# A change to a kernel

A Trainium2 kernel in raw Bass. Each change is traced through the code before it is run; then its result is given, and at the end why.

## The inputs

The reference program's inputs, by name, type and shape:

~~~text
L0_attn_x: float32 [8, 512, 256]
L0_attn_ln_w: float32 [2, 256]
L0_attn_ln_b: float32 [2, 256]
L0_attn_in_proj_w: float32 [2, 1160, 256]
L0_attn_conv_w: float32 [2, 640, 4]
L0_attn_conv_b: float32 [2, 640]
L0_attn_dt_bias: float32 [2, 8]
L0_attn_A_log: float32 [2, 8]
L0_attn_D: float32 [2, 8]
L0_attn_rms_w: float32 [2, 512]
L0_attn_out_proj_w: float32 [2, 256, 512]
L0_ffn_gate_w: float32 [256, 8]
L0_ffn_gate_b: float32 [8]
L0_ffn_w1: float32 [8, 256, 2048]
L0_ffn_b1: float32 [8, 2048]
L0_ffn_w2: float32 [8, 1024, 256]
L0_ffn_b2: float32 [8, 256]
~~~

## The kernel

This version passes the check below. Parts that the changes do not touch are left out, as marked.

~~~python
from contextlib import ExitStack
import concourse.bass as bass
from concourse import mybir
F32 = mybir.dt.float32
F16 = mybir.dt.float16
I32 = mybir.dt.int32
U32 = mybir.dt.uint32
ALU = mybir.AluOpType
ACT = mybir.ActivationFunctionType
AX = mybir.AxisListType
P = 128
NB, T, D = 8, 512, 256
NK = T // P
KD = D // P
NH, HD, DS = 8, 64, 64
DI = NH * HD
NCT = DI // P
NC = NCT + 1
TAPS = 4
DPROJ = 2 * DI + 2 * DS + NH
OX, OBC, ODT = DI, 2 * DI, 2 * DI + 2 * DS
EPS = 1e-5
NE, FF = 8, 1024
NF = FF // P
NTOK = NB * T
NTILE = NTOK // P
W1N, W2N = KD * 2 * FF, NF * D
WEX = W1N + W2N
S1, S2 = 16.0, 32.0
SG = 1.0 / S1
PASSES = ((0, 0), (0, 1), (1, 0))
QROWS = NTOK + P
DUMMY = NE * QROWS
WB = 3
NJ = (2 * NTOK) // P + NE - 1
NJ += -NJ % WB
NJT = NJ + WB
LG = NK
PLAIN = ["dt", "c4", "c0", "c1", "c2", "c3", "z0", "z1", "z2", "ln0", "ln1", "z3"]
WITH3 = ["dt", "c4", "c0", "c1", "c2", "c3", "t0", "t1", "z0", "lg", "z1", "z2", "rk", "ln0", "ln1", "z3"]
FIRST = ["ln0", "ln1"] + PLAIN[:-3] + ["ln0n", "ln1n", "z3"]
ONLY3 = ["t0", "t1", "lg", "rk"]
LAST_HB = 109
USES = {"a0": -1, "a1": 1, "o0": 2, "a2": 3, "o1": 4, "a3": 5, "o2": 6, "o3": 8}
CONV_ORDER = ["c4", "c0", "c1", "c2", "c3"]
MAMBA_UNITS = 2 * NB
NCOUNT_Z = 2 * (NK - 1)
def at_least(eng, sem, count):
    if isinstance(count, int) and count <= 0:
        return
    eng.wait_ge(sem, count)
class Chain:
    def __init__(self, eng, sem, per, unit):
        self.eng, self.sem, self.base, self.per, self.n = eng, sem, per * unit, per, 0
    def link(self, ins):
        self.n += 1
        ins.then_inc(self.sem, 1)
        self.eng.wait_ge(self.sem, self.base + self.n)
    def close(self):
        assert self.n == self.per, (self.n, self.per)
def quarter(n):
    a, b = n * WEX // 4, (n + 1) * WEX // 4
    cuts = [a, W1N, b] if a < W1N < b else [a, b]
    return [(u, v, S1 if v <= W1N else S2) for u, v in zip(cuts, cuts[1:])]
class Step:
    def __init__(self, u, half, layer, parity, fills, half_base, first=False, last=False, s3=False):
        self.u, self.h, self.layer, self.q = u, half, layer, parity
        self.fills, self.hb = fills, half_base
        self.first, self.last, self.s3 = first, last, s3
        self.epilogue = isinstance(u, int) and u >= MAMBA_UNITS
        self.next_layer = 1 if (layer == 1 or (isinstance(u, int) and u == NB - 1)) else 0
    def fill(self, name):
        p = self.fills.index(name)
        return p % 2, self.hb + p // 2
class Chunk:
    def __init__(self, st, k):
        ahead = 1 if k == NK else 0
        self.k, self.u = k % NK, st.u + ahead
        self.q = (st.q + ahead) % 2
        self.kq, self.n = k % 2, NK * self.u + self.k
        self.layer = st.next_layer if ahead else st.layer
        self.u6, self.st = (NCOUNT_Z * self.u), st
    def use(self, kind):
        off = USES[f"{kind}{self.k}"]
        if isinstance(self.u, int):
            if self.u == 0 and off < 0:
                off = 0
            if self.u == MAMBA_UNITS - 1 and off == 8:
                off = 7
        return 8 * self.u + off
# ... lines 91 to 105 left out
def build(nc, x, w_in, conv_w, conv_b, ln_w, ln_b, dt_bias, a_log, d_skip, rms_w, w_out,
          gate_w, gate_b, w_exp, b1, b2, out):
    h1 = nc.dram_tensor("h1", [NB, T, D], F32, kind="Internal").ap()
    hx = nc.dram_tensor("hx", [NB, T, D], F32, kind="Internal").ap()
    x1_rows = nc.dram_tensor("x1_rows", [NTOK, D], F32, kind="Internal").ap()
    queue = nc.dram_tensor("queue", [DUMMY + 4 * P, D], F32, kind="Internal").ap()
    answer = nc.dram_tensor("answer", [NJ * P, D], F32, kind="Internal").ap()
    ctx = ExitStack()
    with ctx:
        def sb(name, shape, dt=F32):
            return ctx.enter_context(nc.sbuf_tensor(name, shape, dt))
        def sem(name):
            return ctx.enter_context(nc.semaphore(name))
# ... lines 119 to 135 left out
        ARENA = 50400
        arena = sb("arena", [P, ARENA])
# ... lines 138 to 208 left out
        w_split = carve(2, 2, WEX, dt=F16)
        b1a, b1v = carve(NE, 2 * NF), carve(NE, NF)
        b2a = carve(NE, D)
        xq = carve(WB, D)
        xh, xl = carve(WB, KD, P, dt=F16), carve(WB, KD, P, dt=F16)
        sg = carve(2, 4, P)
        glu = carve(2, 4 * P)
        acth, actl = carve(WB, NF, P, dt=F16), carve(WB, NF, P, dt=F16)
        yt = carve(WB, D)
        cnt, moved = carve(NE), carve(NE - 1)
# ... lines 219 to 233 left out
        pa = [ctx.enter_context(nc.psum_tensor(f"pa{i}", [P, T], F32)) for i in range(2)]
        pe_ = [ctx.enter_context(nc.psum_tensor(f"pe{i}", [P, T], F32)) for i in range(2)]
        pt = ctx.enter_context(nc.psum_tensor("pt", [P, T], F32))
        pm = ctx.enter_context(nc.psum_tensor("pm", [P, T], F32))
        py = ctx.enter_context(nc.psum_tensor("py", [P, T], F32))
        pz = ctx.enter_context(nc.psum_tensor("pz", [P, T], F32))
        CBT, BTR, CS = pm[:, 0:P], pm[:, P:P + DS], pm[:, P + DS:P + DS + 3 * NH]
        OUT = pm[:, T - D:T]
# ... lines 242 to 291 left out
        w_have = sem("w_have")
        bias_in = sem("bias_in")
        xh_ready, x_done = sem("xh_ready"), sem("x_done")
        high0 = sem("high0")
        c_glu = sem("c_glu")
        high_w = sem("high_w")
        uf_ready, ul_ready = sem("uf_ready"), sem("ul_ready")
# ... lines 299 to 314 left out
        N_PARAMS = 16
        N_CONSTS = 1
        GATE, VALUE = [pe_[0], pe_[1]], [pa[0], pa[1]]
        def rows(dram, b):
            return dram[b].rearrange("(k p) d -> p k d", p=P)
        def over_p(ap, k=None):
            return ap.unsqueeze(2).to_broadcast([ap.shape[0], NH, HD])
        block = ctx.enter_context(nc.Block())
        @block.sync
        def _(sp):
            def turned(v):
                if v == 0:
                    return 1, 1
                return 0, 1 + 6 * v if v <= 10 else 69 + 8 * (v - 11)
            def load_hln(w):
                q = w % 2
                if w >= 2:
                    bank, fills = turned(w - 2)
                    sp.wait_ge(a_full[bank], fills)
                if w < NB:
                    sp.dma_start(hln[:, q], rows(x, w)).then_inc(hln_in[q], 16)
                else:
                    b = min(w - NB, NB - 1)
                    sp.wait_ge(stored[b % 2], 16 * (b // 2 + 1) + 16)
                    sp.dma_start(hln[:, q], rows(h1, b)).then_inc(hln_in[q], 16)
            load_hln(0)
            n_params = [0]
            def param(dst, src):
                sp.dma_start(dst, src).then_inc(params, 16)
                n_params[0] += 1
# ... lines 345 to 393 left out
            def load_rows(i, r):
                row = sp.value_load(plan_i[0:1, bass.ds(WB * i + r, 1)], min_val=0, max_val=DUMMY + (WB - 1) * P)
                sp.dma_start(xq[:, r % WB], queue[bass.ds(row, P), :]).then_inc(xq_in[r % WB], 16)
            for r in range(WB):
                load_rows(0, r)
            sp.dma_start(b1a, b1).then_inc(bias_in, 16)
            sp.dma_start(b2a, b2.unsqueeze(0).to_broadcast([P, NE, D])).then_inc(bias_in, 16)
            with sp.Fori(0, NJ // WB) as i:
                for r in range(WB):
# ... lines 403 to 408 left out
            def load_back(i, q):
                sp.dma_start(back[:, q], x1_rows[bass.ds((2 * i + q) * T, T), :].rearrange(
                    "(k p) d -> p k d", p=P)).then_inc(x1_back[q], 16)
            def store_out(i, q):
                sp.wait_ge(f_out, 2 * i + (q + 1))
                sp.sem_inc(hop, 1)
                sp.dma_start(out[bass.ds((2 * i + q) * T, T), :].rearrange("(k p) d -> p k d", p=P),
                             fin[:, q]).then_inc(out_done[q], 16)
# ... lines 417 to 429 left out
        def _(pe):
            def fill(st, name, product):
                bank, before = st.fill(name)
                at_least(pe, a_free[bank], before)
                product(pa[bank]).then_inc(a_full[bank], 1)
            def s1_fill(st, name):
# ... lines 436 to 438 left out
                if name[:2] == "ln":
                    d, ahead = int(name[2]), not (st.u == -1 and len(name) == 3) if isinstance(st.u, int) else True
                    w, wq = (st.u + 2, st.q) if ahead else (0, 0)
                    if d == 0:
                        pe.wait_ge(ln_done, w + 1)
                    def go(bank):
                        for k in range(NK):
                            ins = pe.transpose(bank[:, k * P:(k + 1) * P], hln[:, wq, k, d * P:(d + 1) * P], ident[:, :])
                        return ins
                elif name == "dt":
                    pe.wait_ge(ul_ready, KD * (v + 1))
                    if isinstance(v, int) and v == 0:
                        pe.wait_ge(prepared, 1)
                    if isinstance(v, int) and v == NB:
                        pe.wait_ge(late_w, 1)
                    def go(bank):
                        for k in range(NK):
                            for n, (d, (a, b)) in enumerate(passes):
                                ins = pe.matmul(bank[:, k * NH:(k + 1) * NH], uT[:, vq, a, d, k * P:(k + 1) * P],
                                                win[:, l, b, d, ODT:ODT + NH], start=(n == 0), stop=(n == len(passes) - 1))
                        return ins
                elif name[0] == "c":
                    c = int(name[1])
                    def go(bank):
                        for n, (d, (a, b)) in enumerate(passes):
                            ins = pe.matmul(bank[:, :], win[:, l, b, d, OX + c * P:OX + (c + 1) * P], uT[:, vq, a, d, :],
                                            start=(n == 0), stop=(n == len(passes) - 1))
                        return ins
                else:
                    k = int(name[1])
                    def go(bank):
                        for n, (d, (a, b)) in enumerate(passes):
                            ins = pe.matmul(bank[:, :], uT[:, vq, a, d, k * P:(k + 1) * P], win[:, l, b, d, 0:DI],
                                            start=(n == 0), stop=(n == len(passes) - 1))
                        return ins
# ... lines 474 to 480 left out
                    def go(bank):
                        for k in range(NK):
                            ins = pe.transpose(bank[:, k * P:(k + 1) * P], x1b[:, w_q, k, d * P:(d + 1) * P], ident[:, :])
                        return ins
# ... lines 485 to 488 left out
                    def go(bank):
                        for k in range(NK):
                            for d in range(KD):
                                ins = pe.matmul(bank[:, k * NE:(k + 1) * NE], x1T[:, d, k * P:(k + 1) * P],
                                                gw[:, d, :], start=(d == 0), stop=(d == KD - 1))
                        return ins
                else:
                    pe.wait_ge(oh_ready, st.u - NB)
                    def go(bank):
                        pe.matmul(bank[:, 0:NK * NE], tri_lt[:, :], oh.rearrange("p k e -> p (k e)"), start=True, stop=True)
                        return pe.matmul(bank[:, NK * NE:2 * NK * NE], ones[:, :], oh.rearrange("p k e -> p (k e)"),
                                         start=True, stop=True)
                fill(st, name, go)
            def do_fills(st, names):
                for n in names:
                    if n in ONLY3:
                        s3_fill(st, n)
                    else:
                        s1_fill(st, n)
# ... lines 508 to 528 left out
            def chunk_z(c):
                pe.wait_ge(z_free, c.u6 + 2 * c.k - 1)
                pe.matmul(pz[:, :], cT[0:DS, c.q, c.k * P:(c.k + 1) * P],
                          state[0:DS, (c.k - 1) % 2].rearrange("p h d -> p (h d)"),
                          start=True, stop=True).then_inc(z_full, 1)
# ... lines 534 to 547 left out
            def chunk_c(c):
                pe.wait_ge(g_ready, c.n + 1)
                pe.wait_ge(pt_free, c.use("o"))
                gk = g[:, c.kq].rearrange("p h d -> p (h d)")
                for t in range(NCT):
                    ins = pe.transpose(pt[:, t * P:(t + 1) * P], gk[:, t * P:(t + 1) * P], ident[:, :])
                ins.then_inc(pt_full, 1)
            def chunk_d(c):
                pe.wait_ge(pt_free, c.use("o") + 1)
                pe.wait_ge(pm_free, c.use("o"))
                passes = [(t, ab) for t in range(NCT) for ab in PASSES]
                for n, (t, (a, b)) in enumerate(passes):
                    ins = pe.matmul(OUT, gT[:, c.kq, a, t, :], wout[:, c.layer, b, t, :],
                                    start=(n == 0), stop=(n == len(passes) - 1))
                ins.then_inc(pm_full, 1)
# ... lines 563 to 594 left out
            def prologue(st):
                do_fills(st, FIRST[:-1])
                chunk_a(Chunk(st, NK))
                do_fills(st, FIRST[-1:])
            pe.wait_ge(consts, N_CONSTS)
            schedule(pe, body, prologue, lambda st: do_fills(st, ONLY3))
            def part(p, hl, first, n):
                return w_split[:, bass.ds(p, 1), hl, first:first + n].rearrange("p a b -> p (a b)")
            def parities(i):
                v = pe.value_load(plan_i[0:1, bass.ds(i + 2 * NJT, 1)], min_val=0, max_val=15)
                return [v % 2, (v // 2) % 2, (v // 4) % 2, v // 8], v % 8
            def turn(i, r):
                b = r % WB
                pe.wait_ge(xq_in[b], 16 * (i + (r // WB + 1)))
                at_least(pe, x_done, WB * i + r)
                for d in range(KD):
                    ins = pe.transpose(pt[:, d * P:(d + 1) * P], xq[:, b, d * P:(d + 1) * P], ident[:, :])
                ins.then_inc(f_t_full, 1)
            def hidden(i, r, p):
                j = WB * i + r
                pe.wait_ge(x_done, j + 1)
                pe.sem_inc(hop, 1)
                with pe.If(p < 1):
                    products(j, r, 0)
                with pe.Else():
                    products(j, r, 1)
# ... lines 621 to 634 left out
            def result(i, r, p):
                b = r % WB
                pe.wait_ge(o_ready, WB * i + (r + 1))
                for half in range(2):
                    pe.wait_ge(act_done, 2 * (WB * i + r) + half + 1)
                    passes = [(hl, a, f) for f in range(4 * half, 4 * half + 4) for hl, a in ((0, acth), (0, actl), (1, acth))]
                    for n, (hl, a, f) in enumerate(passes):
                        ins = pe.matmul(py[:, 0:D], a[:, b, f, :], part(p, hl, W1N + f * D, D),
                                        start=(half == 0 and n == 0), stop=(half == 1 and n == len(passes) - 1))
                ins.then_inc(o_full, 1)
            turn(0, 0)
# ... lines 646 to 653 left out
            def tiles(i, p, buffer):
                for r in range(WB):
                    if buffer is None:
                        hidden(i, r, p[r])
                    else:
                        pe.wait_ge(x_done, WB * i + (r + 1))
                        products(WB * i + r, r, buffer)
                    turn(i, r + 1)
                    result(i - 1 if r == 0 else i, (r - 1) % WB, p[(r - 1) % 4])
            with pe.Fori(1, NJ // WB) as i:
# ... lines 664 to 666 left out
                with pe.Else():
                    with pe.If(three >= 7):
                        tiles(i, p, 1)
                    with pe.Else():
                        tiles(i, p, None)
                    pe.sem_inc(hop, 1)
            p, _ = parities(NJ // WB)
            result(NJ // WB - 1, WB - 1, p[3])
        @block.scalar
        def _(act_e):
            e = act_e
            def wait_fill(st, name):
                bank, before = st.fill(name)
                e.wait_ge(a_full[bank], before + 1)
                return bank, before
            def ln_out(st, name):
                bank, _ = wait_fill(st, name)
                d, ahead = int(name[2]), not (st.u == -1 and len(name) == 3) if isinstance(st.u, int) else True
                w, wq = (st.u + 2, st.q) if ahead else (0, 0)
                e.sem_inc(hop, 1)
                for dst in (uT[:, wq, 0, d, :], uf[:, d, :]):
                    ins = e.activation(dst, pa[bank][:, :], ACT.Identity,
                                       scale=lnw[:, bass.ds(w, 1), d], bias=lnb[:, bass.ds(w, 1), d])
                ins.then_inc(a_free[bank], 1)
            def spread(st, k):
                q, m = (st.q + k // NK) % 2, 4 * st.u + k
                at_least(e, seg_full, 2 * (m - 1))
                if k == NK:
                    e.wait_ge(a_ready, st.u + 2)
                for h in range(NH):
                    ins = e.activation(tri_a[:, k % 2, h], tri_le[:, :], ACT.Copy, scale=a_s[:, q, k % NK, h:h + 1])
                ins.then_inc(tri_ready, 1)
            def conv_first(st, c):
                idx = CONV_ORDER.index(c)
                l, m, mq = st.next_layer, 5 * (st.u + 1) + idx, (1 - st.q + idx) % 2
                bank, _ = wait_fill(st, c)
                at_least(e, xc_done, m - 1)
                ct = int(c[1])
                e.activation(acc[:, mq], pa[bank][:, :], ACT.Identity, scale=cw[:, l, ct, TAPS - 1:TAPS],
                             bias=cb[:, l, ct:ct + 1]).then_inc(acc_init, 1)
            def conv_tanh(st, c):
                idx = CONV_ORDER.index(c)
                mq = (1 - st.q + idx) % 2
                bank, before = st.fill(c)
                e.wait_ge(a_free[bank], before + 1)
                e.activation(th[:, mq], acc[:, mq], ACT.Tanh).then_inc(tanh_ready, 1)
            def z_tanh(st, k):
                bank, _ = wait_fill(st, f"z{k}")
                if k >= 2:
                    b2_, before = st.fill(f"z{k - 2}")
                    e.wait_ge(a_free[b2_], before + 1)
                e.activation(zt[:, k % 2], pa[bank][:, :], ACT.Tanh, scale=0.5 / S1).then_inc(zt_ready, 1)
            def softplus(st):
                v = st.u + 1
                e.wait_ge(sp_in, v + 1)
                e.activation(e1, nab, ACT.Exp).then_inc(c_act, 1)
                e.wait_ge(c_act, v + 1)
                e.activation(l1, e1, ACT.Ln, bias=1.0).then_inc(sp_ln, 1)
# ... lines 725 to 737 left out
            def chunk_c(c):
                q, n, kq = c.q, c.n, c.kq
                e.wait_ge(pt_full, c.use("o") + 1)
                e.activation(gT[:, kq, 0].rearrange("p c t -> p (c t)"), pt[:, :], ACT.Copy, scale=SG).then_inc(gh_ready, 1)
                e.wait_ge(g_ready, n + 1)
                at_least(e, ss_ready, n)
                e.activation(junk, g[:, kq].rearrange("p h d -> p (h d)"), ACT.Square,
                             accum_out=ss[:, q, c.k:c.k + 1]).then_inc(ss_ready, 1)
            def chunk_d(c):
                if c.k == 0:
                    e.wait_ge(stored[c.q], 16 * c.st.h + 16)
                e.wait_ge(pm_full, c.use("o") + 1)
                e.activation(ob[:, c.q, c.k, :], OUT, ACT.Copy, scale=1.0 / S2).then_inc(pm_free, 1)
            def x1_out(st, d):
                bank, _ = wait_fill(st, f"t{d}")
                e.activation(x1T[:, d, :], pa[bank][:, :], ACT.Copy).then_inc(a_free[bank], 1)
            def gap_exp(st):
                e.wait_ge(gap_ready, st.u - NB)
                e.activation(p2, gap, ACT.Exp).then_inc(p2_ready, 1)
            def high_parts(n):
                if n == 0:
                    e.wait_ge(w_raw_in, 64)
                for a, b, scale in quarter(n):
                    ins = e.activation(w_split[:, 0, 0, a:b], w_raw[:, a:b], ACT.Copy, scale=scale)
                ins.then_inc(high0, 1)
# ... lines 763 to 826 left out
                for c, then in zip(CONV_ORDER, CONV_ORDER[1:]):
                    conv_first(st, then)
                    conv_tanh(st, c)
                z_tanh(st, 0)
                conv_tanh(st, CONV_ORDER[-1])
                z_tanh(st, 1)
                z_tanh(st, 2)
                spread(st, NK)
                ln_out(st, "ln0n")
                ln_out(st, "ln1n")
                chunk_a(Chunk(st, NK))
                z_tanh(st, NK - 1)
                spread(st, NK + 1)
            def epilogue(st):
                x1_out(st, 0)
                x1_out(st, 1)
                gap_exp(st)
            e.wait_ge(params, 16 * N_PARAMS)
            e.activation(aneg, aneg, ACT.Exp).then_inc(c_prep, 1)
            def high_weights(l):
                e.activation(win[:, l, 0], win_raw[:, l], ACT.Copy, scale=S1).then_inc(high_w, 1)
                e.wait_ge(c_prep, 3 + l)
                e.activation(wout[:, l, 0], wout_raw[l], ACT.Copy).then_inc(high_w, 1)
            high_weights(0)
            e.wait_ge(prepared, 1)
            schedule(e, body, prologue, epilogue)
            def rows_out(i, r):
                ex_ = e.value_load(plan_i[0:1, bass.ds(WB * i + (r + NJT), 1)], min_val=0, max_val=NE - 1)
                e.wait_ge(w_have, ex_ + 1)
                e.wait_ge(f_t_full, WB * i + (r + 1))
                e.activation(xh[:, r % WB].rearrange("p d t -> p (d t)"), pt[:, 0:KD * P], ACT.Copy).then_inc(xh_ready, 1)
            def tile(i, r):
                j = WB * i + r
                ex_ = e.value_load(plan_i[0:1, bass.ds(WB * i + (r + NJT), 1)], min_val=0, max_val=NE - 1)
                for half in range(2):
                    e.wait_ge(f_full[2 * half], j + 1)
                    at_least(e, act_done, 2 * j - 1 + half)
                    e.sem_inc(hop, 1)
                    for f in range(4):
                        ff = NF + 4 * half + f
                        ins = e.activation(sg[:, half, f, :], GATE[half][:, f * P:(f + 1) * P], ACT.Silu,
                                           bias=b1a[:, bass.ds(ex_, 1), ff], scale=1.0 / S1)
                    ins.then_inc(silu_done[half], 1)
                rows_out(i, r + 1)
            e.wait_ge(plan_done, 1)
            e.wait_ge(bias_in, 32)
            rows_out(0, 0)
            for r in range(WB):
                tile(0, r)
            with e.Fori(1, NJ // WB) as i:
                for r in range(WB):
                    tile(i, r)
            with e.Fori(0, NB // 2) as i:
                for q in range(2):
                    e.wait_ge(f_var, 2 * i + (q + 1))
                    e.activation(fsd[:, q], fve[:, q], ACT.Sqrt).then_inc(f_rs, 1)
        @block.vector
        def _(dve):
            def ln_stats(w, hw, wq):
                ch = Chain(dve, c_dve1, 2, w)
                dve.wait_ge(hln_in[wq], 16 * (hw + 1))
                for k in range(NK):
                    ins = dve.bn_stats(st6[:, k, :], hln[:, wq, k, :])
                ch.link(ins)
                dve.sem_inc(hop, 1)
                for k in range(NK):
                    ins = dve.bn_aggr(mv[:, k, :], st6[:, k, :])
                ch.link(ins)
                ch.close()
                dve.tensor_scalar(ve, mv[:, :, 1], EPS, None, ALU.add).then_inc(ln_var, 1)
            def ln_apply(w, wq):
                dve.wait_ge(ln_rs, w + 1)
                for k in range(NK):
                    ins = dve.tensor_scalar(hln[:, wq, k, :], hln[:, wq, k, :], mv[:, k, 0:1], rs[:, k:k + 1],
                                            ALU.subtract, ALU.mult)
                ins.then_inc(ln_done, 1)
            def wait_fill(st, name):
                bank, before = st.fill(name)
                dve.wait_ge(a_full[bank], before + 1)
                return bank, before
            def u_low(w, wq, d, bank, fills):
                dve.wait_ge(a_free[bank], fills)
                dve.tensor_tensor(uT[:, wq, 1, d, :], uf[:, d, :], uT[:, wq, 0, d, :], ALU.subtract).then_inc(ul_ready, 1)
            def u_lows(st):
                for d in range(KD):
                    bank, before = st.fill(f"ln{d}")
                    u_low(st.u + 2, st.q, d, bank, before + 1)
            def g_low(c):
                dve.wait_ge(gh_ready, c.n + 1)
                dve.scalar_tensor_tensor(gT[:, c.kq, 1].rearrange("p c t -> p (c t)"), pt[:, :], SG,
                                         gT[:, c.kq, 0].rearrange("p c t -> p (c t)"), ALU.mult,
                                         ALU.subtract).then_inc(pt_free, 1)
            def dt_first(st):
                l, v = st.next_layer, st.u + 1
                bank, _ = wait_fill(st, "dt")
                src = pa[bank][:, 0:NK * NH].rearrange("p (k h) -> p k h", k=NK)
                ins = dve.scalar_tensor_tensor(dtr, src, 1.0 / S1, dtb[:, l].unsqueeze(1).to_broadcast([P, NK, NH]),
                                               ALU.mult, ALU.add)
                ins.then_inc(a_free[bank], 1)
                dve.wait_ge(a_free[bank], st.fill("dt")[1] + 1)
                dve.scalar_tensor_tensor(nab, dtr, -1.0, dtr, ALU.mult, ALU.min).then_inc(sp_in, 1)
            def dt_last(st, ch):
                l, v, vq = st.next_layer, st.u + 1, 1 - st.q
                dve.wait_ge(sp_ln, v + 1)
                ch.link(dve.scalar_tensor_tensor(dt_s[:, vq], dtr, 0.0, l1, ALU.max, ALU.add))
                dve.tensor_tensor(a_s[:, vq], dt_s[:, vq], aneg[:, l].unsqueeze(1).to_broadcast([P, NK, NH]),
                                  ALU.mult).then_inc(a_ready, 1)
            def taps(st, c, ch):
                idx, ct, l = CONV_ORDER.index(c), int(c[1]), st.next_layer
                m, mq = 5 * (st.u + 1) + idx, (1 - st.q + idx) % 2
                bank, _ = st.fill(c)
                dve.wait_ge(acc_init, m + 1)
                for s in range(1, TAPS):
                    ins = dve.scalar_tensor_tensor(acc[:, mq, s:T], pa[bank][:, 0:T - s],
                                                   cw[:, l, ct, TAPS - 1 - s:TAPS - s], acc[:, mq, s:T],
                                                   ALU.mult, ALU.add)
                    if s < TAPS - 1:
                        ch.link(ins)
                ins.then_inc(a_free[bank], 1)
            def silu_x(st, c):
                idx, ct, vq = CONV_ORDER.index(c), int(c[1]), 1 - st.q
                m, mq = 5 * (st.u + 1) + idx, (1 - st.q + idx) % 2
                dve.wait_ge(tanh_ready, m + 1)
                if ct < NCT:
                    ins = dve.scalar_tensor_tensor(xcT[:, vq, ct, :], th[:, mq], 1.0, acc[:, mq], ALU.add, ALU.mult)
                else:
                    dve.scalar_tensor_tensor(bT[0:DS, vq], th[0:DS, mq], 1.0, acc[0:DS, mq], ALU.add, ALU.mult)
                    ins = dve.scalar_tensor_tensor(cT[0:DS, vq], th[DS:P, mq], 1.0, acc[DS:P, mq], ALU.add, ALU.mult)
                ins.then_inc(xc_done, 1)
            def z_gate(st, k):
                vq = 1 - st.q
                bank, _ = st.fill(f"z{k}")
                dve.wait_ge(zt_ready, 4 * (st.u + 1) + k + 1)
                dve.scalar_tensor_tensor(zs[:, vq, k, :], zt[:, k % 2], 1.0, pa[bank][:, :], ALU.add,
                                         ALU.mult).then_inc(a_free[bank], 1)
            def end_a(st):
                dve.wait_ge(ss_ready, 4 * st.u)
                dve.tensor_scalar(sve, ss[:, 1 - st.q], 1.0 / (4 * S1 * S1 * DI), EPS, ALU.mult, ALU.add).then_inc(sve_ready, 1)
            def end_b(st):
                wq = 1 - st.q
                dve.wait_ge(srs_ready, st.u)
                dve.wait_ge(pm_free, 8 * st.u + (0 if st.epilogue else 1))
                dve.wait_ge(hres_in[wq], 16 * ((st.h + 1) if wq == 0 else st.h))
                for k in range(NK):
                    ins = dve.scalar_tensor_tensor(ob[:, wq, k, :], ob[:, wq, k, :], srs[:, k:k + 1],
                                                   hres[:, wq, k, :], ALU.mult, ALU.add)
                ins.then_inc(h_ready, 1)
            def chunk_a(c):
                n, kq = c.n, c.kq
                dve.wait_ge(pm_read, n + 1)
                if c.k == 0:
                    dve.wait_ge(a_ready, c.u + 1)
                dve.tensor_tensor(wdt[:, kq], ex[:, kq, 1], dt_s[:, c.q, c.k], ALU.mult).then_inc(wdt_ready, 1)
                dve.tensor_tensor(cbm[:, kq], CBT, tri_le[:, :], ALU.mult).then_inc(pm_free, 1)
            def chunk_mix(c):
                n, kq = c.n, c.kq
                dve.wait_ge(pm_free, c.use("a") + 1)
                dve.wait_ge(e_free, 2 * n + 2)
                at_least(dve, y_full, n - 1)
                dve.tensor_tensor(mix[:, kq], decay[:, kq], cbm[:, kq].unsqueeze(1).to_broadcast([P, NH, P]),
                                  ALU.mult).then_inc(m_done, 1)
            def chunk_b1(c):
                if c.k > 0:
                    dve.wait_ge(z_full, c.u6 + 2 * c.k)
                    dve.tensor_tensor(y1[:, c.kq], pz.rearrange("p (h d) -> p h d", h=NH), over_p(ex[:, c.kq, 0]),
                                      ALU.mult).then_inc(z_free, 1)
# ... lines 993 to 1012 left out
            def s3_stats(st):
# ... lines 1014 to 1022 left out
                ch.link(ins)
                dve.tensor_scalar(rve, rmv[:, :, 1], EPS, None, ALU.add).then_inc(r_var, 1)
                return ch
            def s3_apply(st):
                wq = 1 - st.q
                dve.wait_ge(r_rs, st.u - NB)
                before = st.h - 1 if wq == 1 else st.h
                dve.wait_ge(stored[wq], 16 * before + 16)
                dve.wait_ge(scattered[wq], 128 * (before - 4) + 16)
                for k in range(NK):
                    ins = dve.tensor_scalar(x1b[:, wq, k, :], ob[:, wq, k, :], rmv[:, k, 0:1], rrs[:, k:k + 1],
                                            ALU.subtract, ALU.mult)
                ins.then_inc(x1_ready, 1)
# ... lines 1036 to 1054 left out
            def s3_place(st, ch):
# ... lines 1056 to 1059 left out
                dve.wait_ge(p2_ready, st.u - NB)
                dve.tensor_scalar(gap, p2, 1.0, None, ALU.add)
                prev = count
                for k in range(NK):
# ... lines 1064 to 1080 left out
            def body(st):
# ... lines 1082 to 1106 left out
                if s1:
                    silu_x(st, "c0")
                    taps(st, "c1", ch1)
                if s1 and not s3:
                    taps(st, "c2", ch1)
                chunk_b2(c[1])
                if s1 and s3:
                    taps(st, "c2", ch1)
                if s1:
# ... lines 1116 to 1156 left out
            def low_parts(n):
                dve.wait_ge(high0, n + 1)
                for a, b, scale in quarter(n):
                    ins = dve.scalar_tensor_tensor(w_split[:, 0, 1, a:b], w_raw[:, a:b], scale, w_split[:, 0, 0, a:b],
                                                   ALU.mult, ALU.subtract)
                if n == 3:
                    ins.then_inc(w_have, 1)
# ... lines 1164 to 1186 left out
            def epilogue(st):
                end_a(st)
                end_b(st)
                ch3 = s3_stats(st)
                low_parts(0)
                s3_apply(st)
                low_parts(1)
                low_parts(2)
                s3_top(st, ch3)
                low_parts(3)
                s3_place(st, ch3)
# ... lines 1198 to 1201 left out
            dve.wait_ge(params, 16 * N_PARAMS)
            dve.tensor_scalar(cw, cw, 0.5 / S1, None, ALU.mult)
            dve.tensor_scalar(cb, cb, 0.5, None, ALU.mult)
            dve.tensor_scalar(rmsw, rmsw, S2 / (2 * S1 * SG), None, ALU.mult).then_inc(c_prep, 1)
            dve.wait_ge(c_prep, 2)
            dve.tensor_scalar(aneg, aneg, -1.0, None, ALU.mult)
            for l in range(2):
                for c in range(NCT):
                    ins = dve.tensor_scalar(wout_raw[l][:, c, :], wout_raw[l][:, c, :], rmsw[:, l, c:c + 1], None, ALU.mult)
                ins.then_inc(c_prep, 1)
            def low_weights(l, done):
                dve.wait_ge(high_w, 2 * l + 1)
                dve.scalar_tensor_tensor(win[:, l, 1], win_raw[:, l], S1, win[:, l, 0], ALU.mult, ALU.subtract)
                dve.wait_ge(high_w, 2 * l + 2)
                dve.tensor_tensor(wout[:, l, 1], wout_raw[l], wout[:, l, 0], ALU.subtract).then_inc(done, 1)
# ... lines 1217 to 1220 left out
            def step(ins):
                at[0] += 1
                ins.then_inc(c_plan, 1)
                dve.wait_ge(c_plan, at[0])
            def cells(ap, n=NJT):
                return ap.unsqueeze(2).to_broadcast([1, n, NE])
            jr, jd = jrow[0:1, :], jdum[0:1, :]
            row_f, e_f = plan_f[0:1, 0:NJT], plan_f[0:1, NJT:2 * NJT]
            par_f, len_f = plan_f[0:1, 2 * NJT:3 * NJT], plan_f[0:1, 3 * NJT:3 * NJT + NE]
            step(dve.tensor_scalar(j128, jrow[:, 0:NTILE], float(P), None, ALU.mult))
            step(dve.tensor_tensor(cnt, count[:, :], qbase[:, :], ALU.subtract))
            dve.tensor_copy(len_f, cnt[0:1, :])
            step(dve.tensor_tensor(tcmp, cnt.unsqueeze(2).to_broadcast([P, NE, NTILE]),
                                   j128.unsqueeze(1).to_broadcast([P, NE, NTILE]), ALU.is_gt))
            step(dve.tensor_reduce(nt, tcmp, AX.X, ALU.add))
            step(dve.tensor_copy(end[0:1, 0:1], nt[0:1, 0:1]))
            for e in range(1, NE):
                step(dve.tensor_tensor(end[0:1, e:e + 1], end[0:1, e - 1:e], nt[0:1, e:e + 1], ALU.add))
            step(dve.tensor_tensor(cmp_[0:1], cells(jr), end[0:1].unsqueeze(1).to_broadcast([1, NJT, NE]), ALU.is_ge))
            dve.tensor_reduce(e_f, cmp_[0:1, :, 0:NE - 1], AX.X, ALU.add)
            dve.tensor_scalar(usedj[0:1], cmp_[0:1, :, NE - 1], -1.0, 1.0, ALU.mult, ALU.add)
            step(dve.tensor_tensor(cmp_nt[0:1], cmp_[0:1], nt[0:1].unsqueeze(1).to_broadcast([1, NJT, NE]), ALU.mult))
            dve.tensor_reduce(stj[0:1], cmp_nt[0:1], AX.X, ALU.add)
            step(dve.tensor_tensor(cmp_[0:1], cmp_[0:1], sign[0:1, :].unsqueeze(1).to_broadcast([1, NJT, NE]), ALU.mult))
            step(dve.tensor_reduce(ej[0:1], cmp_[0:1, :, 0:NE - 1], AX.X, ALU.add))
            NG = NJT // WB
            par, packed = ej[0:1].rearrange("p (g r) -> p g r", r=WB), par_f[:, 0:NG]
            step(dve.tensor_copy(packed, par[:, :, 0]))
            for m in range(1, WB):
                step(dve.scalar_tensor_tensor(packed, par[:, :, m], float(1 << m), packed, ALU.mult, ALU.add))
            step(dve.scalar_tensor_tensor(packed[:, 1:NG], par[:, 0:NG - 1, WB - 1], float(1 << WB), packed[:, 1:NG],
                                          ALU.mult, ALU.add))
            step(dve.tensor_tensor(tmpj[0:1], jr, stj[0:1], ALU.subtract))
            step(dve.tensor_scalar(tmpj[0:1], tmpj[0:1], float(P), None, ALU.mult))
            step(dve.scalar_tensor_tensor(tmpj[0:1], e_f, float(QROWS), tmpj[0:1], ALU.mult, ALU.add))
            step(dve.tensor_tensor(tmpj[0:1], tmpj[0:1], jd, ALU.subtract))
            step(dve.tensor_tensor(tmpj[0:1], tmpj[0:1], usedj[0:1], ALU.mult))
            dve.tensor_copy(plan_f[0:1, 3 * NJT + NE:3 * NJT + 2 * NE], end[0:1, :])
            step(dve.tensor_tensor(row_f, tmpj[0:1], jd, ALU.add))
            dve.tensor_copy(plan_i[0:1, :], plan_f[0:1, :]).then_inc(plan_done, 1)
            step(dve.tensor_scalar(moved, nt[:, 0:NE - 1], float(P), -float(QROWS), ALU.mult, ALU.add))
            for s in range(2):
                step(dve.tensor_tensor(behind, route[:, :, 2 + s].unsqueeze(2).to_broadcast([P, NTILE, NE - 1]),
                                       qbase[:, 1:NE].unsqueeze(1).to_broadcast([P, NTILE, NE - 1]), ALU.is_ge))
                step(dve.tensor_tensor(behind, behind, moved.unsqueeze(1).to_broadcast([P, NTILE, NE - 1]), ALU.mult))
                step(dve.tensor_reduce(shift, behind, AX.X, ALU.add))
                step(dve.tensor_tensor(rows_u[:, :, s], route[:, :, 2 + s], shift, ALU.add))
            dve.wait_ge(bias_in, 32)
            dve.tensor_scalar(b1v, b1a[:, :, 0:NF], S1, None, ALU.mult).then_inc(c_glu, 1)
            dve.sem_inc(o_ready, 1)
            def rows_low(i, r):
                dve.wait_ge(xh_ready, WB * i + (r + 1))
                dve.tensor_tensor(xl[:, r % WB].rearrange("p d t -> p (d t)"), pt[:, 0:KD * P],
                                  xh[:, r % WB].rearrange("p d t -> p (d t)"), ALU.subtract).then_inc(x_done, 1)
            def gated(i, r):
                j = WB * i + r
                ex_ = dve.value_load(plan_i[0:1, bass.ds(WB * i + (r + NJT), 1)], min_val=0, max_val=NE - 1)
                for half in range(2):
                    dve.wait_ge(f_full[2 * half + 1], j + 1)
                    dve.wait_ge(silu_done[half], j + 1)
                    dve.sem_inc(hop, 1)
                    for f in range(4):
                        ff = 4 * half + f
                        ins = dve.scalar_tensor_tensor(glu[:, half, f * P:(f + 1) * P], VALUE[half][:, f * P:(f + 1) * P],
                                                       b1v[:, bass.ds(ex_, 1), ff], sg[:, half, f, :],
                                                       ALU.add, ALU.mult)
                    ins.then_inc(c_glu, 1)
                    dve.wait_ge(c_glu, 4 * j + 2 * half + 2)
                    high = acth[:, r, 4 * half:4 * half + 4].rearrange("p f t -> p (f t)")
                    dve.tensor_copy(high, glu[:, half]).then_inc(c_glu, 1)
                    dve.wait_ge(c_glu, 4 * j + 2 * half + 3)
                    dve.tensor_tensor(actl[:, r, 4 * half:4 * half + 4].rearrange("p f t -> p (f t)"), glu[:, half],
                                      high, ALU.subtract).then_inc(act_done, 1)
            def result(i, r, first):
                b = r % WB
                ex_ = dve.value_load(plan_i[0:1, bass.ds(WB * i + (r + NJT), 1)], min_val=0, max_val=NE - 1)
                dve.wait_ge(o_full, WB * i + (r + 1))
                if not first:
                    dve.wait_ge(ans_out[b], 16 * i)
                dve.sem_inc(hop, 1)
                dve.scalar_tensor_tensor(yt[:, b], py[:, 0:D], 1.0 / (S1 * S2),
                                         b2a[:, bass.ds(ex_, 1), :].rearrange("p o d -> p (o d)"),
                                         ALU.mult, ALU.add).then_inc(o_ready, 1)
            rows_low(0, 0)
            for r in range(WB):
                gated(0, r)
                rows_low(0, r + 1)
                if r > 0:
                    result(0, r - 1, True)
            gated(1, 0)
            rows_low(1, 1)
            result(0, WB - 1, True)
            for r in range(1, WB):
                gated(1, r)
                rows_low(1, r + 1)
                result(1, r - 1, False)
            with dve.Fori(2, NJ // WB) as i:
                for r in range(WB):
                    gated(i, r)
                    rows_low(i, r + 1)
                    result(i - 1 if r == 0 else i, (r - 1) % WB, False)
            result(NJ // WB - 1, WB - 1, False)
            def slots(i, q):
                for s in range(2):
                    ins = dve.tensor_copy(slot_c[:, q, s * LG:(s + 1) * LG],
                                          rows_u[:, bass.ds(LG * (2 * i + q), LG), s])
                ins.then_inc(idx_ready, 1)
            def finish(i, q, ahead):
                ch = Chain(dve, c_fin, 6, 2 * i + q)
                dve.wait_ge(got[q], 32 * LG * (i + 1))
                dve.wait_ge(x1_back[q], 16 * (i + 1))
                dve.sem_inc(hop, 1)
                if ahead:
                    slots(i + 1, q)
                ch.link(dve.tensor_copy(wv[:, q], route[:, bass.ds(LG * (2 * i + q), LG), :]))
                for k in range(LG):
                    ins = dve.scalar_tensor_tensor(fsum[:, q, k], got1[:, q, k], wv[:, q, k, 0:1], back[:, q, k],
                                                   ALU.mult, ALU.add)
                ch.link(ins)
                for k in range(LG):
                    ins = dve.scalar_tensor_tensor(fsum[:, q, k], got2[:, q, k], wv[:, q, k, 1:2], fsum[:, q, k],
                                                   ALU.mult, ALU.add)
                ins.then_inc(f_sum, 1)
                dve.wait_ge(f_sum, 2 * i + (q + 1))
                for k in range(LG):
                    ins = dve.bn_stats(fst[:, q, k], fsum[:, q, k])
                ch.link(ins)
                dve.sem_inc(hop, 1)
                for k in range(LG):
                    ins = dve.bn_aggr(fmv[:, q, k], fst[:, q, k])
                ch.link(ins)
                dve.tensor_scalar(fve[:, q], fmv[:, q, :, 1], EPS, None, ALU.add).then_inc(f_var, 1)
                dve.wait_ge(f_rs, 2 * i + (q + 1))
                ch.link(dve.reciprocal(frs[:, q], fsd[:, q]))
                if not (isinstance(i, int) and i == 0):
                    dve.wait_ge(out_done[q], 16 * i)
                for k in range(LG):
# ... lines 1358 to 1361 left out
                dve.sem_inc(f_out, 1)
            for q in range(2):
                slots(0, q)
            for q in range(2):
                finish(0, q, True)
            with dve.Fori(1, NB // 2 - 1) as i:
                for q in range(2):
                    finish(i, q, True)
            for q in range(2):
                finish(NB // 2 - 1, q, False)
        @block.gpsimd
        def _(pool):
            own = [0]
            def next_(ins):
                own[0] += 1
                ins.then_inc(c_pool, 1)
                pool.wait_ge(c_pool, own[0])
            next_(pool.memset(zeros[:, :], 0.0))
            for s in range(2):
                row = DUMMY + s * P
                pool.dma_start(queue[row:row + P, :], zeros[:, :]).then_inc(scattered[s], 16)
            next_(pool.memset(ones[:, :], 1.0))
            pool.memset(half_neg[:, :], -0.5)
            pool.iota(sign_i[:, :], [[0, NE // 2], [-2, 2]], base=1, channel_multiplier=0)
            pool.iota(jrow_i[:, :], [[1, NJT]], base=0, channel_multiplier=0)
            next_(pool.iota(jdum_i[:, :], [[0, NJT // WB], [P, WB]], base=DUMMY, channel_multiplier=0))
            pool.tensor_copy(sign[:, :], sign_i[:, :])
            pool.tensor_copy(jrow[:, :], jrow_i[:, :])
            next_(pool.tensor_copy(jdum[:, :], jdum_i[:, :]))
            pool.tensor_copy(iota_e[:, :], jrow[:, 0:NE])
            pool.tensor_scalar(qbase[:, :], jrow[:, 0:NE], float(QROWS), 0.0, ALU.mult, ALU.add)
            pool.tensor_scalar(count[:, :], jrow[:, 0:NE], float(QROWS), 0.0, ALU.mult, ALU.add)
            pool.affine_select(out=tri_le[:, :], in_=ones[:, :], compare_op=ALU.is_ge, fill=0.0, base=0,
                               pattern=[[1, P]], channel_multiplier=-1)
            pool.affine_select(out=tri_lt[:, :], in_=ones[:, :], compare_op=ALU.is_gt, fill=0.0, base=0,
                               pattern=[[1, P]], channel_multiplier=-1)
            pool.affine_select(out=tri_gt[:, :], in_=ones[:, :], compare_op=ALU.is_gt, fill=0.0, base=0,
                               pattern=[[-1, P]], channel_multiplier=1)
            next_(pool.affine_select(out=ident[:, :], in_=ones[:, :], compare_op=ALU.is_equal, fill=0.0, base=0,
                                     pattern=[[-1, P]], channel_multiplier=1))
            pool.sem_inc(consts, 1)
            def by_head(ap):
                return ap.unsqueeze(2).to_broadcast([ap.shape[0], NH, HD])
            def load_weights(e):
                for n in range(4):
                    if n > 0:
                        pool.wait_ge(w_raw_in, 16 * (4 * e + n))
                    a, b = n * WEX // 4, (n + 1) * WEX // 4
                    pool.dma_start(w_raw[:, a:b], w_exp[e, :, a:b]).then_inc(w_raw_in, 16)
            def split(e):
                p = e % 2
                for n in range(4):
                    for a, b, scale in quarter(n):
                        raw, high, low = w_raw[:, a:b], w_split[:, p, 0, a:b], w_split[:, p, 1, a:b]
                        pool.tensor_scalar(high, raw, scale, 0.0, ALU.mult, ALU.add)
                        next_(pool.tensor_scalar(raw, raw, scale, 0.0, ALU.mult, ALU.add))
                        ins = pool.tensor_tensor(low, raw, high, ALU.subtract)
                next_(ins)
                pool.sem_inc(w_have, 1)
            def rsqrt_ln(w):
                pool.wait_ge(ln_var, w + 1)
                pool.tensor_tensor(rs, ve, half_neg[:, :], ALU.pow).then_inc(ln_rs, 1)
            def end(st):
                pool.wait_ge(sve_ready, st.u)
                pool.tensor_tensor(srs, sve, half_neg[:, :], ALU.pow).then_inc(srs_ready, 1)
            def add_x(st):
                wq = 1 - st.q
                pool.wait_ge(h_ready, st.u)
                pool.tensor_tensor(hres[:, wq], ob[:, wq], hres[:, wq], ALU.add).then_inc(hx_ready, 1)
            def rsqrt_x1(st):
                pool.wait_ge(r_var, st.u - NB)
                pool.tensor_tensor(rrs, rve, half_neg[:, :], ALU.pow).then_inc(r_rs, 1)
            def scatter(m, mq, first, end_):
                if first == 0:
                    pool.wait_ge(slot_ready, m + 1)
                    pool.sem_inc(hop, 1)
                for n in range(first, end_):
                    pool.indirect_dma_start(queue, bass.IndirectOffsetOnAxis(ap=slot[:, mq, n:n + 1], axis=0),
                                            x1b[:, mq, n % NK, :], None).then_inc(scattered[mq], 16)
            def scatter_before(st, first, end_):
                if st.s3 and not (isinstance(st.u, int) and st.u == NB + 1):
                    scatter(st.u - NB - 2, st.q, first, end_)
            def operands(c):
                q, n, k, kq, u6 = c.q, c.n, c.k, c.kq, c.u6
                pool.wait_ge(pt_free, c.use("a") + 1)
                at_least(pool, y_full, n - 1)
                pool.tensor_tensor(dtx[:, kq], xs[:, kq], by_head(dt_s[:, q, k]), ALU.mult).then_inc(dtx_ready, 1)
                if k < NK - 1:
                    pool.wait_ge(wdt_ready, n + 1)
                    at_least(pool, z_full, (u6 + 1) if k == 2 else (u6 - 1 - 2 * k))
                    pool.tensor_tensor(xw[:, kq], xs[:, kq], by_head(wdt[:, kq]), ALU.mult).then_inc(xw_ready, 1)
# ... lines 1453 to 1458 left out
            def add_xd(c):
                pool.wait_ge(z_free, c.u6 + 2 * c.k)
                pool.wait_ge(xd_ready, c.n + 1)
                pool.tensor_tensor(y1[:, c.kq], y1[:, c.kq], xd[:, c.kq], ALU.add).then_inc(ysum_ready, 1)
            def gated(c):
                n, k, kq = c.n, c.k, c.kq
                pool.wait_ge(y_free, n + 1)
                at_least(pool, ss_ready, n - 1)
                before = {0: -1, 1: 1, 2: 3, 3: 5}[k]
                if isinstance(c.u, int) and c.u == 0 and k < 2:
                    before = 0
                at_least(pool, pt_free, 8 * c.u + before if before or k >= 2 else 0)
                pool.tensor_tensor(g[:, kq], y2[:, kq], zs[:, c.q, k].rearrange("p (h d) -> p h d", h=NH),
                                   ALU.mult).then_inc(g_ready, 1)
            def body(st):
# ... lines 1474 to 1482 left out
                if st.s3:
                    rsqrt_x1(st)
                if not st.first and not st.s3:
                    add_x(st)
                add_xd(c[1])
# ... lines 1488 to 1502 left out
            def prologue(st):
                rsqrt_ln(1)
                operands(Chunk(st, NK))
            def epilogue(st):
                end(st)
                scatter(NB - 2, 0, 0, 4)
                rsqrt_x1(st)
                scatter(NB - 2, 0, 4, 2 * NK)
                scatter(NB - 1, 1, 0, 2 * NK)
# ... lines 1512 to 1530 left out
            def gather(i, q, first):
                pool.wait_ge(idx_ready, 2 * i + (q + 1))
                if not first:
                    pool.wait_ge(f_sum, 2 * i + (q - 1))
                pool.sem_inc(hop, 1)
                for s, dst in enumerate((got1, got2)):
                    for k in range(LG):
                        m = s * LG + k
                        pool.indirect_dma_start(dst[:, q, k, :], None, answer,
                                                bass.IndirectOffsetOnAxis(ap=slot_c[:, q, m:m + 1], axis=0)
                                                ).then_inc(got[q], 16)
# ... lines 1542 to 1546 left out
def kernel(**inputs):
# ... lines 1548 to 1551 left out
    def get(name):
        return _np.asarray(inputs["L0_" + name])
    def columns(a, tiles):
        a = a.reshape((a.shape[0], tiles, P) + a.shape[2:])
        return _np.moveaxis(a, 2, 0)
    def by_partition(a, tiles):
        return a.reshape(NE, tiles, P, -1).transpose(0, 2, 1, 3).reshape(NE, P, -1)
    laid = {
# ... lines 1560 to 1571 left out
        "gate_b": get("ffn_gate_b"),
        "w_exp": _np.concatenate([by_partition(get("ffn_w1"), KD), by_partition(get("ffn_w2"), NF)], axis=2),
        "b1": get("ffn_b1").reshape(NE, 2 * NF, P).transpose(2, 0, 1),
        "b2": get("ffn_b2"),
    }
    nc = _bacc.Bacc("TRN2", target_bir_lowering=False, num_devices=1)
    arrays, args = {}, []
    for name, a in laid.items():
        a = _np.ascontiguousarray(a)
        arrays[f"in_{name}"] = a
        args.append(nc.dram_tensor(f"in_{name}", a.shape, _mybir.dt.from_np(a.dtype), kind="ExternalInput").ap())
    args.append(nc.dram_tensor("out_0", (NTOK, D), F32, kind="ExternalOutput").ap())
# ... lines 1584 to 1587 left out
~~~

## The check

Each version is built for the chip and then run in the instruction-level simulator with its race detector on. The run must end, and the outputs must be finite and agree with the reference within bounds. A version can fail by a data race, a semaphore race, a deadlock, NaN or inf, wrong values, a read of memory that it has not written, or a refusal by the build. The simulator fills memory that was never written with NaN and refuses most reads of bytes that still belong to an earlier tile. The race detector takes semaphore waits and drains, with what follows from them, as order. Queue order serves between TensorE's matmuls and transposes, except in the row-tile case below; on another engine it does not order a compute instruction's write after an earlier compute instruction's read, whatever the distance. It also counts as data races, when nothing orders them, two engines on one PSUM bank and 32-partition quadrant, reads included; two matmuls from different row tiles of one tiling mode into one bank and quadrant; and two Pool instructions in which different Q7 cores both read or both write the same 16 partitions, the cores being counted from each operand's start partition. A wait on an engine's compute instruction covers its earlier compute instructions. Most reads of SBUF or PSUM bytes last written under another tensor's name are refused, padding included.

## Change 1, to the kernel above

~~~diff
--- before.py
+++ after.py
@@ -869,8 +869,8 @@
                     ins.then_inc(silu_done[half], 1)
                 rows_out(i, r + 1)
             e.wait_ge(plan_done, 1)
+            rows_out(0, 0)
             e.wait_ge(bias_in, 32)
-            rows_out(0, 0)
             for r in range(WB):
                 tile(0, r)
             with e.Fori(1, NJ // WB) as i:
@@ -1265,8 +1265,6 @@
                 step(dve.tensor_tensor(behind, behind, moved.unsqueeze(1).to_broadcast([P, NTILE, NE - 1]), ALU.mult))
                 step(dve.tensor_reduce(shift, behind, AX.X, ALU.add))
                 step(dve.tensor_tensor(rows_u[:, :, s], route[:, :, 2 + s], shift, ALU.add))
-            dve.wait_ge(bias_in, 32)
-            dve.tensor_scalar(b1v, b1a[:, :, 0:NF], S1, None, ALU.mult).then_inc(c_glu, 1)
             dve.sem_inc(o_ready, 1)
             def rows_low(i, r):
                 dve.wait_ge(xh_ready, WB * i + (r + 1))
@@ -1302,6 +1300,9 @@
                                          b2a[:, bass.ds(ex_, 1), :].rearrange("p o d -> p (o d)"),
                                          ALU.mult, ALU.add).then_inc(o_ready, 1)
             rows_low(0, 0)
+            dve.wait_ge(bias_in, 32)
+            dve.tensor_scalar(b1v, b1a[:, :, 0:NF], S1, None, ALU.mult).then_inc(c_glu, 1)
+            dve.wait_ge(c_glu, 1)
             for r in range(WB):
                 gated(0, r)
                 rows_low(0, r + 1)
@@ -1404,7 +1405,7 @@
                 return ap.unsqueeze(2).to_broadcast([ap.shape[0], NH, HD])
             def load_weights(e):
                 for n in range(4):
-                    if n > 0:
+                    if n > 0 and e > 0:
                         pool.wait_ge(w_raw_in, 16 * (4 * e + n))
                     a, b = n * WEX // 4, (n + 1) * WEX // 4
                     pool.dma_start(w_raw[:, a:b], w_exp[e, :, a:b]).then_inc(w_raw_in, 16)
~~~

### Trace

1. The hunks in order.
 - ScalarE: `rows_out(0, 0)` moves ahead of `e.wait_ge(bias_in, 32)`. It touches `plan_i`, `w_have`, `f_t_full`, `pt`, `xh[0]`, `xh_ready`.
 - VectorE: the `bias_in` wait and the `b1v` instruction leave their place before `dve.sem_inc(o_ready, 1)`.
 - VectorE: both return after `rows_low(0, 0)`, with a new `dve.wait_ge(c_glu, 1)`.
 - Pool: `if n > 0 and e > 0` drops the waits on `w_raw_in` at 16, 32 and 48 for expert 0.

2. ScalarE operands. `rows_out(0, 0)` loads the expert from `plan_i`, waits `w_have >= ex_+1` and `f_t_full >= 1`, then copies `pt[:, 0:256]` into `xh[:, 0]`. No bias is read. `plan_i` stays behind `plan_done`. `b1a` is first read in `tile(0, 0)`, after the wait for 32, which is the full count of both bias DMAs. Closed.

3. Did the old bias wait protect the bytes of `xh` in the arena? The carving is left out. SP issues `load_rows(0, 0..2)` and then the bias loads, with no wait printed between them. `f_t_full >= 1` follows PE's `turn(0, 0)`, which waits `xq_in[0] >= 16`, a DMA that SP issued after its same earlier waits. That order therefore still reaches ScalarE through `f_t_full`, and SP's further row loads write only `xq`. Nothing printed is lost.

4. Can the new order hang? PE's first turn needs `xq_in[0]` = 16, and `at_least(pe, x_done, 0)` returns at once. SP's bias loads need neither `xh_ready` nor `x_done` in the printed lines. ScalarE raises `xh_ready` to 1; VectorE `rows_low(0, 0)` raises `x_done` to 1; then both wait for `bias_in`, which only DMAs raise. No cycle.

5. `o_ready`. The increment now runs without waiting for the biases. The preceding `step` on `rows_u` has been waited for. PE `result(0, 0)` waits for 1, met only by this increment; the next trip waits for 2, met by VectorE `result(0, 0)`. PE also needs `act_done`, which comes after the bias wait on VectorE. The last wait is `NJ`, fed by this increment plus `NJ-1` results. Counts unchanged.

6. `b1v` before its readers. Formerly `rows_low`'s `x_done` came after the `b1v` write, so the way through PE and `f_full` covered it. Now `x_done` = 1 comes earlier than the write, so that cover is gone. Is `gated(0, 0)` then a stale read? The Trainium skill's VectorE page warns that the pipeline drain does not make a read after a write on the same engine safe. The added `dve.wait_ge(c_glu, 1)` waits on the write's own increment, before any gated instruction. Closed.

7. `c_glu` counts. `b1v` gives 1. Trip `j=0`, half 0: GLU gives 2, the wait is 2; the high copy gives 3, the wait is 3. Half 1: 4 and 5. For `j=1`, half 0, the wait is 6 and the count becomes 6. For the last `j=NJ-1`, half 1, the waits are `4NJ` and `4NJ+1`, matching. No other increment can meet the wait for 1.

8. Other biases and WAR. `b2a` is read in VectorE `result(0, 0)`, behind the moved wait. `rows_low(0, 0)` reads `pt` and `xh` and writes `xl`; the `b1v` write touches none of these names. It now comes later than before, and every VectorE plan instruction before it is covered by waited steps. `rows_low` is ordered by `xh_ready`, which carries ScalarE's and PE's order from step 3.

9. Expert 0 loads. `WEX` = 4096+2048 = 6144, so the four DMAs write columns 0:1536, 1536:3072, 3072:4608, 4608:6144. They are disjoint. All four can now be in flight on one semaphore. The Trainium skill's DMA page warns that an intermediate count does not identify which DMA landed. Is an intermediate count still used? `high_parts(0)` waits 64, the sum of all four, so every byte has landed; parts 1 to 3 follow on the same engine. VectorE reads behind `high0`. Closed for the printed reader.

10. Expert 1. Pool waits 80, 96, 112 between its pieces, one in flight at a time. Its first piece is called from left-out lines. The old code waited only up to 48 for expert 0, so the fourth load's landing already had to be covered there by something else. An expert-1 increment filling 64 would need that call unordered with `high_parts`, which the deleted waits did not prevent either. `e` is a Python int as `split` uses it, counting with `own`. Four descriptors sets of 128 rows at 6 KiB look modest beside the eight unwaited scatters.

11. Weighing. No fault is found. The riskiest access is the `b1v` read in `gated(0, 0)`, closed by `dve.wait_ge(c_glu, 1)`; next is the shared `w_raw_in`, closed by `e.wait_ge(w_raw_in, 64)`. What remains is the left-out Pool code. The forecast is a pass.

Verdict before the run: it passes the check (chance of passing: 87 in 100).

### Result

The version passed the check.

## Why change 1 passed

A near version failed with a data race:

~~~text
RaceCondition: Single-core race (core 0)
READ(arena) without proper synchronization with prior op WRITE(arena) which is DVE instruction #1631, but this READ is only synchronized with DVE instructions through #1630.
Prior Instruction I-13303 : DVE TensorScalarPtr wait:S[bias_in]>=32 out=[dt.float32@arena_set+18560:[[50400, 128], [1, 64]]] in=[dt.float32@arena_set+18432:[[50400, 128], [16, 8], [1, 8]], 16] op0=AluOpType.mult reverse0=False op1=AluOpType.bypass reverse1=False apply_transpose=False is_tensor_scalar_addr=False is_scalar_tensor_tensor=False is_tensor_tensor_scan=False negate_second_output=False  update:S[c_glu]++1
[cut]
~~~

From that version to this one:

~~~diff
--- before.py
+++ after.py
@@ -1303,4 +1303,5 @@
             dve.wait_ge(bias_in, 32)
             dve.tensor_scalar(b1v, b1a[:, :, 0:NF], S1, None, ALU.mult).then_inc(c_glu, 1)
+            dve.wait_ge(c_glu, 1)
             for r in range(WB):
                 gated(0, r)
~~~

The place most easily broken is the first read of `b1v` in `gated(0, 0)`. Moving `dve.tensor_scalar(b1v, ...)` after `rows_low(0, 0)` removes its old cover. In the kernel before the change the write preceded the `x_done` increment in `rows_low(0, 0)`. PE `hidden` waits `x_done`, its products, whose lines are left out, raise `f_full`, and `gated` waits `f_full`, so a wait on a later VectorE instruction covered the write. Now `x_done` comes first.

The line that keeps the new order right is `dve.wait_ge(c_glu, 1)`, which waits on the write's own increment. Without it, the first `c_glu` wait is for 2, after the GLU instruction has already read `b1v`. The near version shows this. Its prior write is I-13303, waiting `S[bias_in]>=32`, with 64 output elements (NE*NF = 64), scaling by 16 and updating `S[c_glu]++1`. The read is synchronized only through VectorE #1630, one short of #1631. The reader's name is cut, but it is likely the first `scalar_tensor_tensor` of `gated(0, 0)`.

The message reports only that the read is not synchronized with the VectorE write; that the reader is on VectorE too comes from the code, where only `gated` reads `b1v`. The rule that such a read needs a wait is on the Trainium skill's VectorE page.

The trace in hindsight. The forecast was right. Step 6 decided it: it saw that `x_done` no longer covers the `b1v` write and that the added wait does, which the near version's message confirms. The recounts hold: `c_glu` waits 2, 3, 4, 5, then 6, ending at 4NJ and 4NJ+1; `WEX` is 6144 in pieces of 1536; four loads give 64; expert 1 waits 80, 96 and 112.

Steps 3, 8 and 10 rest partly on left-out carving, SP and Pool lines. The result settles those doubts for the checker, including the four loads in flight on `w_raw_in`; a chip was not run.

To carry over. When a write moves past an instruction whose increment formerly carried its completion round through another engine, recheck the first reader on the same engine. If that path no longer covers the write, a wait that covers the write, such as one on its own increment, or an explicit drain must stand before the read.
